# A change to a kernel

A Trainium2 kernel in raw Bass. Each change is traced through the code before it is run; then its result is given, and at the end why.

## The inputs

From the reference program:

~~~python
kernel_name = 'mk_seq_preln_d4_jaxref_r8_82fd76'
~~~

The reference program's inputs, by name, type and shape:

~~~text
L0_attn_x: float32 [2, 1024, 256]
L0_attn_Wq: float32 [256, 256]
L0_attn_bq: float32 [256]
L0_attn_Wk: float32 [256, 256]
L0_attn_bk: float32 [256]
L0_attn_Wv: float32 [256, 256]
L0_attn_bv: float32 [256]
L0_attn_Wo: float32 [256, 256]
L0_attn_bo: float32 [256]
L0_ffn_in_gamma: float32 [256]
L0_ffn_in_beta: float32 [256]
L0_ffn_agg_w: float32 [256, 256]
L0_ffn_agg_b: float32 [256]
L0_ffn_pn_gamma: float32 [256]
L0_ffn_pn_beta: float32 [256]
L0_ffn_d1_w: float32 [256, 1024]
L0_ffn_d1_b: float32 [1024]
L0_ffn_d2_w: float32 [1024, 256]
L0_ffn_d2_b: float32 [256]
L0_ffn_bc_w: float32 [256, 256]
L0_ffn_bc_b: float32 [256]
L0_ffn_gate_w: float32 [256, 256]
L0_ffn_gate_b: float32 [256]
L0_ffn_out_gamma: float32 [256]
L0_ffn_out_beta: float32 [256]
L1_attn_Wq: bfloat16 [4, 256, 256]
L1_attn_bq: bfloat16 [4, 256]
L1_attn_Wk: bfloat16 [4, 256, 256]
L1_attn_bk: bfloat16 [4, 256]
L1_attn_Wv: bfloat16 [4, 256, 256]
L1_attn_bv: bfloat16 [4, 256]
L1_attn_Wo: bfloat16 [4, 256, 256]
L1_attn_bo: bfloat16 [4, 256]
L1_ffn_w_norm: float32 [256]
L1_ffn_w_router: float32 [256, 32]
L1_ffn_w_gate: float32 [32, 256, 176]
L1_ffn_w_up: float32 [32, 256, 176]
L1_ffn_w_down: float32 [32, 176, 256]
L1_ffn_sw_gate: float32 [256, 704]
L1_ffn_sw_up: float32 [256, 704]
L1_ffn_sw_down: float32 [704, 256]
L1_ffn_w_shared_gate: float32 [256, 1]
L2_attn_ln_w: float32 [256]
L2_attn_ln_b: float32 [256]
L2_attn_in_proj_w: float32 [1288, 256]
L2_attn_dt_bias: float32 [8]
L2_attn_A_log: float32 [8]
L2_attn_Dp: float32 [8]
L2_attn_norm_w: float32 [512]
L2_attn_out_proj_w: float32 [256, 512]
L2_attn_fc1_w: float32 [1024, 256]
L2_attn_fc1_b: float32 [1024]
L2_attn_fc2_w: float32 [256, 1024]
L2_attn_fc2_b: float32 [256]
L2_ffn_gate_w: float32 [8, 256]
L2_ffn_expert_gate: float32 [8, 176, 256]
L2_ffn_expert_up: float32 [8, 176, 256]
L2_ffn_expert_down: float32 [8, 256, 176]
L2_ffn_shared_gate: float32 [352, 256]
L2_ffn_shared_up: float32 [352, 256]
L2_ffn_shared_down: float32 [256, 352]
L3_attn_w_qkvz: float32 [8192, 256]
L3_attn_w_ba: float32 [64, 256]
L3_attn_conv_w: float32 [6144, 1, 4]
L3_attn_A_log: float32 [32]
L3_attn_dt_bias: float32 [32]
L3_attn_norm_weight: float32 [64]
L3_attn_w_out: float32 [256, 2048]
L3_ffn_w_gate_up: float32 [2048, 256]
L3_ffn_w_proj: float32 [256, 1024]
~~~

## The kernel

This version passes the check below. Parts that the changes do not touch are left out, as marked.

~~~python
import numpy as np
from contextlib import ExitStack
import concourse.bass as bass
from concourse import mybir
FIRST_STAGE, LAST_STAGE = 0, 7
F32 = mybir.dt.float32
BF16 = mybir.dt.bfloat16
I32 = mybir.dt.int32
U32 = mybir.dt.uint32
ALU = mybir.AluOpType
ACT = mybir.ActivationFunctionType
AX = mybir.AxisListType
P = 128
B, S, H = 2, 1024, 256
T = B * S
# ... lines 16 to 28 left out
        self.ps = es.enter_context(nc.psum_tensor("ps", [P, 8, BANK], F32))
class Phase:
    def __init__(self, core, tag):
        self.core, self.nc, self.tag, self.es, self.sems = core, core.nc, tag, ExitStack(), []
# ... lines 33 to 76 left out
def layer_norm(core, tag):
    nc = core.nc
    with Phase(core, tag) as ph:
# ... lines 80 to 84 left out
        h_ready, turned, copied = ph.sem("h"), ph.sem("turned"), ph.sem("copied")
# ... lines 86 to 125 left out
    nc, ps, hT, dram = core.nc, core.ps, core.hT, core.dram
# ... lines 127 to 447 left out
def thought0(core):
    nc, ps, hT, dram = core.nc, core.ps, core.hT, core.dram
    with Phase(core, "f0") as ph:
# ... lines 451 to 457 left out
        gate = ph.sb("gate", [P, NT, H])
# ... lines 459 to 469 left out
        HALF = NT // B
        ON_POOL = 5
        chain = ps[:, 4, :]
        SUM, VAR, LIN = chain[:, 0:B], ps[:, 5, 0:B], ps[:, 6, 0:MC0 * B].rearrange("p (m b) -> p m b", b=B)
        both = lambda v: v.unsqueeze(2).broadcast_to([P, v.shape[1], B])
        over = lambda v: v.unsqueeze(1).broadcast_to([P, KC, B])
        @block.sync
        def _(sp):
            for dst, name in ((cols, "f0_cols"), (agg, "f0_agg"), (gate_w, "f0_gate_w")):
                sp.dma_start(dst[:], dram[name]).then_inc(load_first, 16)
            for dst, name in ((d1, "f0_d1"), (d2, "f0_d2"), (bc, "f0_bc"), (bc_b, "f0_bc_b"), (gate_b, "f0_row_gate_b"), (out_g, "f0_row_g"), (out_b, "f0_row_b")):
                src = dram[name]
                if name.startswith("f0_row"):
                    src = src.broadcast_to([P, H])
# ... lines 484 to 667 left out
    nc, ps, hT, dram = core.nc, core.ps, core.hT, core.dram
# ... lines 669 to 854 left out
EG = 4
# ... lines 856 to 870 left out
    ps, hT = core.ps, core.hT
# ... lines 872 to 897 left out
def route1(core, rows_in, wv, gidx, sgu, sd, sgate, wgu, wd):
    nc, ps, hT, dram, x1 = core.nc, core.ps, core.hT, core.dram, core.h
    with Phase(core, "r1") as ph:
        wn, wr = ph.sb("wn", [P, H]), ph.sb("wr", [P, KC, E1 + 1])
        before, base = ph.sb("before", [P, P]), ph.sb("base", [P, E1])
# ... lines 903 to 923 left out
        HALF = NT // 2
# ... lines 925 to 979 left out
        def _(pe):
# ... lines 981 to 997 left out
            flat = mask[:].rearrange("p t e -> p (t e)")
# ... lines 999 to 1004 left out
        def _(dve):
# ... lines 1006 to 1036 left out
            flat = lambda v: v.rearrange("p t e -> p (t e)")
# ... lines 1038 to 1079 left out
def expert_rows1(core, rows_in, rows_out, wgu, wd):
    nc, ps, dram = core.nc, core.ps, core.dram
    with Phase(core, "e1") as ph:
# ... lines 1083 to 1087 left out
        turned, xT_ready, gu, silu_ready, hid_ready, down, y_ready = (
            ph.sem(n) for n in ("turned", "xT", "gu", "silu", "hid", "down", "y"))
# ... lines 1090 to 1094 left out
        def _(sp):
            def one(ap, g, dims):
                return ap[bass.ds(g, 1)].rearrange(f"o p {dims} -> (o p) {dims}")
# ... lines 1098 to 1167 left out
    nc, ps = core.nc, core.ps
# ... lines 1169 to 1219 left out
def layout_experts1(a):
    g = lambda n: a["L1_ffn_" + n]
    gate, up = (g(n).reshape(E1 // EG, EG, KC, P, F1).transpose(0, 3, 1, 2, 4) for n in ("w_gate", "w_up"))
# ... lines 1223 to 1243 left out
def affine_norm2(core):
    nc, ps, dram, h = core.nc, core.ps, core.dram, core.h
    with Phase(core, "n2") as ph:
# ... lines 1247 to 1249 left out
        load, stat, aggr, std_ready, own_dve, x_h, centred, scaled, h_ready, turned, copied = (
# ... lines 1251 to 1301 left out
def scan2(core, y):
    nc, ps, hT, dram = core.nc, core.ps, core.hT, core.dram
    with Phase(core, "c2") as ph:
# ... lines 1305 to 1312 left out
        upto, after = ph.sb("upto", [P, P]), ph.sb("after", [P, P])
        identb, notyet = ph.sb("identb", [P, P], BF16), ph.sb("notyet", [P, 4, P], BF16)
        eg, egr, egc = (ph.sb(n, [P, NT, NH2]) for n in ("eg", "egr", "egc"))
        egh = ph.sb("egh", [P, NT, J2])
        xdt, xde, xdp = (ph.sb(n, [P, 2, DI2]) for n in ("xdt", "xde", "xdp"))
        gate = ph.sb("gate", [P, 2, DI2])
# ... lines 1319 to 1373 left out
        def _(pe):
# ... lines 1375 to 1393 left out
            flat = dA[:].rearrange("p t h -> p (t h)")
# ... lines 1395 to 1421 left out
            def outputs(n):
                t, s, b = order[n], n % 2, order[n] // NQ
                cols = slice(t * P, (t + 1) * P)
                if n >= 2:
                    pe.wait_ge(st_r, n - 1)
                if n >= 1:
                    pe.wait_ge(inter_r, n)
                for j in range(J2):
                    last = pe.matmul(ps[:, 6, j * KV2 * HD2:(j + 1) * KV2 * HD2], cT[:, j, cols], st[:, b, j, :, :], start=True, stop=True)
                last.then_inc(interp, 1)
                pe.wait_ge(x_r, 2 * n + 2)
                for g in range(KV2):
                    last = pe.matmul(ps[64 * g:64 * g + 64, 7, 0:J2 * HD2], tok[:, t, P + 64 * g:P + 64 * g + 64],
                                     xde[:, s, g * J2 * HD2:(g + 1) * J2 * HD2], start=True, stop=True)
                last.then_inc(upd, 1)
                pe.wait_ge(m_r, n + 1)
                if n >= 1:
                    pe.wait_ge(y_r, n)
                for h in range(NH2):
                    last = pe.matmul(ps[:, 5, h * HD2:(h + 1) * HD2], dec[:, s, h, :], xdt[:, s, h * HD2:(h + 1) * HD2],
                                     start=True, stop=True)
                last.then_inc(intra, 1)
# ... lines 1444 to 1574 left out
    nc, ps, hT, dram = core.nc, core.ps, core.hT, core.dram
# ... lines 1576 to 1650 left out
    nc, ps, hT, dram = core.nc, core.ps, core.hT, core.dram
# ... lines 1652 to 1663 left out
        (load_r, load, const, logit, ex_in, ex_r, own_dve, w_r, turned, wT_r, gu, silu_r, wsp, hid_r, down, x_added) = (
            ph.sem(n) for n in ("load_r", "load", "const", "logit", "ex_in", "ex", "own_dve", "w", "turned", "wT", "gu", "silu", "wsp",
                                "hid", "down", "x"))
# ... lines 1667 to 1793 left out
def layout_experts2(a):
    g = lambda n: a["L2_ffn_" + n]
    gate = np.concatenate([g("shared_gate"), g("expert_gate").reshape(-1, H)]).T
# ... lines 1797 to 1808 left out
NH3, DK3, CH3 = 32, 64, 64
PAIRS3 = NH3 // 2
TAPS3 = 4
NC3 = S // CH3
HALF = CH3
# ... lines 1814 to 1818 left out
UPTO, AFTER, SUM, BLK = (slice(i * P, (i + 1) * P) for i in range(4))
# ... lines 1820 to 1825 left out
def attention3(core):
    with Phase(core, "d3") as outer:
        ct = outer.sb("const", [P, NCONST3])
        names = ("beta", "gl", "eg", "egr", "gcs")
        beta, gl, eg, egr, gcs = (outer.sb(n, [P, B, PAIRS3, NC3]) for n in names)
        gates3(core, ct, beta, gl, eg, egr, gcs)
        heads3(core, ct, beta, gl, eg, egr, gcs)
def gates3(core, ct, beta, gl, eg, egr, gcs):
    nc, ps, hT, dram = core.nc, core.ps, core.hT, core.dram
    with Phase(core, "b3") as ph:
# ... lines 1836 to 1840 left out
        flat = lambda v: v[:].rearrange("p b i c -> p (b i c)")
# ... lines 1842 to 1903 left out
        def _(dve):
# ... lines 1905 to 1916 left out
            dve.tensor_tensor(flat(egr), flat(eg), flat(gl), ALU.subtract).then_inc(mag_r, 1)
# ... lines 1918 to 1922 left out
            dve.tensor_scalar(flat(gl), flat(eg), -1.0, None, ALU.mult).then_inc(gl_r, 1)
def heads3(core, ct, beta, gl, eg, egr, gcs):
    nc, ps, hT, dram = core.nc, core.ps, core.hT, core.dram
    with Phase(core, "h3") as ph:
# ... lines 1927 to 1929 left out
        compact = lambda name: ph.sb(name, [P, NC3, HALF])
# ... lines 1931 to 1934 left out
        ka = [ph.sb(f"ka{n}", [P, NC3, 2, HALF]) for n in range(2)]
        vk = core.h[:].rearrange("p t n -> p (t n)").rearrange("p (b c a n) -> p b c a n", b=2, c=NC3, a=2)
        gm, dec, xT, mT, wc, u_, pT, st = (compact(n) for n in ("gm", "dec", "xT", "mT", "wc", "u", "pT", "st"))
        y, xx = ph.sb("y", [P, NC3, DB2]), ph.sb("xx", [P, 2, NC3, DB2])
        qe = [ph.sb(f"qe{b}", [P, NC3, HALF]) for b in range(2)]
        nT, sq = compact("nT"), compact("sq")
        o = ph.sb("o", [P, S])
        ssr, sse, rec, bep, kds, sqv = (ph.sb(n, [P, NC3]) for n in ("ssr", "sse", "rec", "bep", "kds", "sqv"))
        ksq = mT
        rs = sq
        sqo = sq[:].rearrange("p c n -> p (c n)")
        DIAG = DB3 * DB3
        gm_flat, wc_flat = (v[:].rearrange("p c n -> p (c n)") for v in (gm, wc))
        nq, nd, xb = gm_flat[:, 0:2 * DIAG], gm_flat[:, 2 * DIAG:3 * DIAG], gm_flat[:, 3 * DIAG:4 * DIAG]
        xm, xmT = wc_flat[:, 0:2 * DIAG], wc_flat[:, 2 * DIAG:4 * DIAG]
# ... lines 1950 to 1960 stand in the diff
        A3, B3, C3, D3 = 0, 2, 4, 6
        GC4, HB = NC3 // 4, BANK // 2
        PROJ = (B3, B3 + 1, A3, A3 + 1, B3 + 1, B3)
# ... lines 1964 to 1970 stand in the diff
        grp = lambda g: slice(GC3 * g, GC3 * (g + 1))
        half = lambda g: slice(BANK * g, BANK * (g + 1))
        quarter = lambda r: slice(32 * r, 32 * r + 32)
        side = lambda r: slice(32 * (r % 2), 32 * (r % 2) + 32)
        cross = lambda h, c: (h + c) % 2
        mask = lambda m: ct[:, m].unsqueeze(1).broadcast_to([P, GC3, HALF])
        flat = lambda v: v.rearrange("p c n -> p (c n)")
        parted = lambda v: v.rearrange("p (j a) n -> p a j n", a=2)
        each = lambda v: v.rearrange("p (j a) -> p a j", a=2)
        turned = lambda n: ps[:, n:n + 2, :].rearrange("p a (j n) -> p a j n", n=HALF)
# ... lines 1981 to 1983 left out
        scal = lambda v, pr, b: v[:, b, at(pr), :].rearrange("p o c -> p (o c)")
        per_chunk = lambda v: v.unsqueeze(2).broadcast_to([P, v.shape[1], HALF])
        by_parity = lambda v: each(v).unsqueeze(3).broadcast_to([P, 2, GC3, HALF])
        tap = lambda pr, kind, n: cw[:, at(pr), kind, n:n + 1].rearrange("p o n -> p (o n)")
        QSCALE = DK3 * 1e-3
        one = lambda r: ct[quarter(r), SUM.start + r // 2 * HALF:SUM.start + r // 2 * HALF + 1].unsqueeze(1).broadcast_to([32, NC3, DB2])
# ... lines 1990 to 2041 left out
        def _(pool):
            def gates(f):
                n, pr, b = f
                pool.wait_ge(xm_d, 2 * n)
                for g in range(2):
                    pool.tensor_tensor(gm[:, grp(g), :], mask(LE), per_chunk(scal(gl, pr, b)[:, grp(g)]), ALU.mult).then_inc(gm_d, 1)
            def scaled(f):
                n, pr, b = f
                for g in range(2):
# ... lines 2051 to 2064 stand in the diff
                for k in range(DB3 - 1):
                    below, left = DB3 - 1 - k, k + 1
                    column = grid(nd)[:, k + 1:DB3, k:k + 1].broadcast_to([P, below, left])
                    row = xb[:, k * DB3:k * DB3 + left].unsqueeze(1).broadcast_to([P, below, left])
                    part = tmp[:, 0:below * left].rearrange("p (i c) -> p i c", c=left)
                    target = grid(xb)[:, k + 1:DB3, 0:left]
                    c.link(pool.tensor_tensor(part, column, row, ALU.mult))
                    c.link(pool.tensor_tensor(target, target, part, ALU.subtract))
                assert c.n == SUBS
            def spread(f, p):
                pool.wait_ge(gm_d, 2 * p[0] + 2) if p else pool.wait_ge(xm_d, 2 * f[0] + 2)
                pool.wait_ge(x_d, 2 * f[0] + 2)
                for r in (1, 3):
                    pool.tensor_tensor(xT[quarter(r), :, side(r)], xx[quarter(r), 1, :, :], one(r), ALU.mult).then_inc(xt_d, 1)
                pool.wait_ge(xt_d, 2 * f[0] + 1 + r // 2)
            def squares(t):
                n, pr, b = t
                for g in range(2):
                    pool.wait_ge(qsq_d, 2 * n + 2)
                    pool.wait_ge(sqo_d, 2 * n + 2)
                    pool.tensor_tensor(sqo[:, half(g)], sqo[:, half(g)], qsq[:, b, half(g)], ALU.add).then_inc(sqa, 1)
            def gated(t):
                n, pr, b = t
                for g in range(2):
                    pool.wait_ge(o_d, 2 * n + 2)
                    pool.wait_ge(zv, 2 * n + g + 1)
                    pool.tensor_tensor(o[:, half(g)], o[:, half(g)], zs[:, b, half(g)], ALU.mult).then_inc(rz, 1)
# ... lines 2092 to 2098 left out
            def start(f, p):
                pool.tensor_copy(identb[:], core.ident[:]).then_inc(const, 1)
                pool.tensor_copy(notyet[:], ct[:, NOTYET].unsqueeze(1).broadcast_to([P, GC3, HALF])).then_inc(const, 1)
                pool.memset(xT[:], 0.0).then_inc(const, 1)
                pool.wait_ge(const, 3)
# ... lines 2104 to 2109 stand in the diff
                spread(f, p)
            def step(t, u, f, p):
                if f:
# ... lines 2113 to 2121 stand in the diff
                if f:
                    spread(f, p)
            def end(t):
# ... lines 2125 to 2128 left out
        def _(pe):
            pe.wait_ge(const, 3)
            def hold(sem, value):
                pe.wait_ge(sem, value)
                pe.nop(nofuse=True)
# ... lines 2134 to 2137 left out
            def little(n, lhsT, rhs, tiles, some=range(NC3)):
                for c in some:
                    for r, to in tiles:
                        last = pe.matmul(ps[quarter(to), n, c * DB2:(c + 1) * DB2], lhsT(r, c), rhs(r, c), start=True, stop=True,
# ... lines 2142 to 2188 left out
            def key_products(f, g):
                for c in range(GC3 * g, GC3 * (g + 1)):
                    for h in range(2):
                        to = cross(h, c)
                        last = pe.matmul(ps[rows(to), KK[g] + c % 2, c % GC3 // 2 * P:(c % GC3 // 2 + 1) * P], cv[rows(h), 0, c * CH3:(c + 1) * CH3],
                                         cv[rows(h), 0:2, c * CH3:(c + 1) * CH3], start=True, stop=True, tile_position=(64 * h, 64 * to))
                last.then_inc(kk, 1)
# ... lines 2196 to 2200 left out
            def out_part(t, k, j):
                n, pr, b = t
                if j == 0:
                    pe.wait_ge(woload, 16 * pr + 16)
                    pe.wait_ge(on_d, 2 * n + k // 2 + 1)
                tile = 2 * k + j
                last = pe.matmul(ps[:, POUT[k], j * H:(j + 1) * H], o[:, tile * P:(tile + 1) * P], wo[:], start=True, stop=True)
                if j == 1:
                    last.then_inc(y_p, 1)
            def project_out(t, k):
                for j in range(2):
                    out_part(t, k, j)
            DIAGONAL, FIRST = [(r, r) for r in range(4)], [(0, 0), (2, 2)]
# ... lines 2214 to 2222 left out
            def inverse_z(f, beside=None):
                hold(y_d, f[0] + 1)
                hold(xd_d, 2 * f[0] + 2)
                for part in range(4):
# ... lines 2227 to 2229 left out
                    one = little(ZB, lambda r, c: xx[quarter(r), 1, c, :], lambda r, c: y[quarter(r), c, :], FIRST, some)
                    two = turned_z(range(GC4 // 2 * part, GC4 // 2 * (part + 1)))
                one.then_inc(xy, 1)
            def turned_z(some):
                return little(ZTB, lambda r, c: y[quarter(r), c, :], lambda r, c: xx[quarter(r), 1, c, :], DIAGONAL, some)
            def inverse_zt(f, beside=None):
                for part in range(2, 4):
                    if beside:
                        beside(part - 2)
                    last = turned_z(range(GC4 * part, GC4 * (part + 1)))
                last.then_inc(xy, 1)
            def inverse_below(f):
                hold(x_d, 2 * f[0] + 1)
                little(BELOWB, lambda r, c: nT[quarter(r), c, side(r + 1)], lambda r, c: xx[quarter(r), 0, c, :], BELOW).then_inc(nx, 1)
            def inverse_above(f):
                hold(x_d, 2 * f[0] + 2)
                hold(y4_d, 2 * f[0] + 2)
                little(ABOVEB, lambda r, c: y[quarter(r), c, :], lambda r, c: xx[quarter(r), 1, c, :], ABOVE).then_inc(tt, 1)
            def start(f, p):
                for m in range(6):
                    if m in (4, 5):
                        pe.wait_ge(ev, 2 if m == 4 else 1)
                    project(f, m)
                hold(ev, 6)
                turn_keys(f)
                decay(f)
# ... lines 2256 to 2262 stand in the diff
                hold(egx, 2)
                turn_values(f)
                pe.wait_ge(at_d, 2)
                for m in range(6):
                    if m == 2:
                        pe.wait_ge(v_ev, 1)
                    if m in (4, 5):
                        pe.wait_ge(ev, 8 if m == 4 else 7)
                    project(p, m)
                hold(ev, 12)
                inverse_y(f)
                inverse_z(f)
                inverse_zt(f)
                inverse_below(f)
                inverse_above(f)
            def key_side(t, u, f):
                n, pr, b = u
                def values_and_keys(g):
                    for c in range(GC3 * g, GC3 * (g + 1)):
                        last = pair(lambda r: ps[r, UW[g] + c % 2, c % GC3 // 2 * P:(c % GC3 // 2 + 1) * P],
                                    lambda r: xT[r, c, :], lambda r: vk[r, b, c, :, :])
                    last.then_inc(uw_p, 1)
                def key_sums(g):
                    hold(w_d, 2 * n + g + 1)
                    hold(u_d, 2 * n + g + 1)
                    for c in range(GC3 * g, GC3 * (g + 1)):
                        for h in range(2):
                            to = cross(h, c)
# ... lines 2291 to 2303 stand in the diff
                hold(v_ev, n + 1)
                if t:
                    hold(s_d, (NC3 - 1) * n)
                values_and_keys(0)
                if f:
# ... lines 2309 to 2320 stand in the diff
                    pe.wait_ge(at_d, 2 * f[0] + 1)
                    decay_upto(f)
                hold(mt_d, 2 * n + 2)
                hold(pt_d, 2 * n + 2)
            def states(t, u, f, p, first, last):
                n, pr, b = u
                def beside(c):
                    if c == 0 and p:
                        pe.wait_ge(at_d, 2 * f[0] + 2)
# ... lines 2330 to 2332 left out
                    if c == 2 and t:
                        pe.wait_ge(egx, 2 * n + 4 if f else 2 * n + 2)
                        mean_square(t)
                    if c == 3:
                        if p:
                            pe.wait_ge(ev, 6 * p[0] + 1)
                        elif f:
                            pe.wait_ge(at_d, 2 * f[0] + 2)
                        project_z(u, 0)
                    if c in (4, 5) and p:
                        if t:
                            pe.wait_ge(lnd, 2 * t[0] + c - 3)
                        else:
                            pe.wait_ge(egx, 2 * f[0] + 2)
                        project(p, c - 2)
                    if c == 6 and t:
                        if p:
                            pe.wait_ge(ev, 6 * p[0] + 2)
                        project_out(t, 0)
# ... lines 2352 to 2386 stand in the diff
                        for h in range(2):
                            own = cross(h, c)
                            last = pe.matmul(ps[rows(h), D3 + c % 2, 0:HALF], ka[b][rows(own), c, 0, :], u_[rows(own), c, :],
# ... lines 2390 to 2392 left out
                    if c % 2 == 1 and c > 1:
                        hold(o_p, NC3 * n + c - 1)
                    for h in range(2):
                        own = cross(h, c)
                        last = pe.matmul(res(h, c), u_[rows(own), c, :], ka[b][rows(own), c, 1, :], start=True, stop=(c == 0),
                                         tile_position=(64 * own, 64 * (1 - h)))
                    if c == 0:
                        last.then_inc(o_p, 1)
                    if c % 2 == 1:
                        last.then_inc(loc, 1)
                def across(c):
                    hold(s_d, (NC3 - 1) * n + c)
                    if c % 2 == 1:
                        hold(loc, GC3 * n + c // 2 + 1)
                    if c < NC3 - 1:
# ... lines 2408 to 2414 left out
                    last.then_inc(o_p, 1)
                res = lambda h, c: ps[rows(1 - h), C3 + c % 2, c // 2 * HALF:(c // 2 + 1) * HALF]
                if first == 0:
                    within(0)
                for c in range(first, last):
                    if c >= 1:
                        across(c)
                    if c < NC3 - 1:
# ... lines 2423 to 2428 left out
            def late(t, u, f, p):
                states(t, u, f, p, CUT, NC3)
            def end(t):
                n = t[0]
                pe.wait_ge(xa, 4 * n + 4)
# ... lines 2434 to 2443 stand in the diff
            start((0, 0, 0), (1, 0, 1))
            first_step = (None, (0, 0, 0), (1, 0, 1), (2, 1, 0))
            early(*first_step)
# ... lines 2447 to 2461 left out
        def _(act):
            act.wait_ge(load, 32)
            def projected(p, m):
# ... lines 2465 to 2467 left out
                src = ps[:, PROJ[m], :]
                if m == 2 and not (isinstance(n, int) and n == 0):
                    act.wait_ge(qe_d, 2 * n)
                    act.wait_ge(qsq_d, 2 * n)
                act.activation(raw[:, kind, half(tb)], src, ACT.Copy)
                act.activation(cv[:, kind, half(tb)], src, ACT.Copy, scale=tap(pr, kind, TAPS3 - 1)).then_inc(ev, 1)
            def gate_logits(u, tb):
                n, pr, b = u
                act.wait_ge(pz, 2 * n + tb + 1)
# ... lines 2477 to 2484 stand in the diff
            def roots(f):
                n = f[0]
                act.wait_ge(sqv_r, 2 * n + 1)
                act.activation(sqv[:], sqv[:], ACT.Exp, scale=0.5).then_inc(sqv_r, 1)
            def decays(f):
                n = f[0]
                act.wait_ge(seg, n + 1)
                for a in range(2):
                    act.activation(parted(dec)[:, a], ps[:, A3 + a, :].rearrange("p (j n) -> p j n", n=HALF), ACT.Exp).then_inc(dec_d, 1)
            def decays_upto(f):
                n, pr, b = f
                for g in range(2):
                    act.wait_ge(eg_p, 2 * n + g + 1)
                    act.activation(flat(qe[b][:, grp(g), :]), ps[:, A3 + g, :], ACT.Exp).then_inc(egx, 1)
            def query_squares(f, h, t=None):
                n, pr, b = f
                if t:
                    act.wait_ge(sqa, 2 * t[0] + 2)
                act.wait_ge(cv_d, 9 * n + 6)
                act.activation(qsq[rows(1 - h), b, :], cv[rows(h), 1, :], ACT.Square, scale=QSCALE).then_inc(qsq_d, 1)
            def compacted(f):
                n, pr, b = f
                act.wait_ge(nt_d, 2 * n + 2)
                for r in range(3):
                    act.activation(y[quarter(r), :, :], nT[quarter(r), :, side(r)], ACT.Copy).then_inc(nc_d, 1)
            def logs(t):
                n = t[0]
                for g in range(2):
                    act.wait_ge(ms_p, 2 * n + g + 1)
                    act.activation(flat(rs[:, grp(g), :]), ps[:, MEAN[g], :], ACT.Ln, bias=ct[:, EPSO]).then_inc(lnd, 1)
            def norms(t):
                n = t[0]
                for g in range(2):
                    act.wait_ge(lnd, 2 * n + g + 1)
                    act.activation(flat(rs[:, grp(g), :]), flat(rs[:, grp(g), :]), ACT.Exp, scale=-0.5).then_inc(rs_d, 1)
            def inverse_pieces(f):
# ... lines 2521 to 2523 left out
                act.activation(y[quarter(1), :, :], small(BELOWB)[quarter(1)], ACT.Copy).then_inc(y4_d, 1)
                act.wait_ge(x_d, 2 * n + 2)
                for r in (0, 2):
                    act.activation(xT[quarter(r), :, side(r)], xx[quarter(r), 1, :, :], ACT.Copy).then_inc(xtx, 1)
                act.wait_ge(tt, n + 1)
                act.activation(xT[quarter(0), :, DB2:HALF], small(ABOVEB)[quarter(0)], ACT.Copy, scale=-1.0).then_inc(xtx, 1)
            def start(f, p):
# ... lines 2531 to 2534 left out
                compacted(f)
# ... lines 2536 to 2543 left out
            def step(t, u, f, p):
                n, pr, b = u
                def parts(g):
# ... lines 2547 to 2566 stand in the diff
                    projected(p, 0)
                if f:
                    query_squares(f, 1, t)
# ... lines 2570 to 2582 left out
                    projected(p, 3)
                gate_logits(u, 1)
                if p:
                    projected(p, 4)
# ... lines 2587 to 2602 stand in the diff
        @block.vector
        def _(dve):
            LINKS = 3
            dve.wait_ge(load, 32)
            def convolve(p, e):
                n, pr, b = p
                kind, back = e // 3, e % 3 + 1
                dve.wait_ge(ev, 6 * n + 2 * kind + 2)
                if back >= 2:
                    dve.wait_ge(cv_d, 9 * n + e)
                d = cv[:, kind, back:S]
                dve.scalar_tensor_tensor(out=d, in0=raw[:, kind, 0:S - back], scalar=tap(pr, kind, TAPS3 - 1 - back), in1=d,
                                         op0=ALU.mult, op1=ALU.add).then_inc(cv_d, 1)
# ... lines 2616 to 2622 stand in the diff
                c.link(dve.reciprocal(rec[:], sse[:]))
# ... lines 2624 to 2631 stand in the diff
                dve.wait_ge(sqv_r, 2 * n + 2)
                dve.tensor_tensor(parted(vk[:, b, :, 0, :]), turned(A3), by_parity(sqv[:]), ALU.mult).then_inc(v_ev, 1)
            def decayed(f, g):
                n, pr, b = f
                src = wide(KK[g])
                dve.wait_ge(kk, 2 * n + g + 1)
                dve.wait_ge(db_d, 2 * n + g + 1)
                dve.tensor_tensor(parted(nT[:, grp(g), :]), src[:, :, :, 0, :], parted(dec[:, grp(g), :]), ALU.mult).then_inc(nt_d, 1)
            def decayed_pairs(f, g):
                n, pr, b = f
                src = wide(KK[g])
                dve.tensor_tensor(parted(ka[b][:, grp(g), 1, :]), src[:, :, :, 1, :], parted(dec[:, grp(g), :]), ALU.mult).then_inc(at_d, 1)
            def diagonals(f):
                n = f[0]
                dve.wait_ge(nc_d, 3 * (n + 1))
                dve.wait_ge(nc3_d, n + 1)
                dve.wait_ge(eg_p, 2 * (n + 1))
                dve.transpose(nq, blocks(y[:])).then_inc(nq_d, 1)
            def gather(f):
                n = f[0]
                halves = nq.rearrange("p (i x c) -> p i x c", x=2, c=DB3)
                dve.wait_ge(nq_d, n + 1)
                dve.scalar_tensor_tensor(out=grid(nd), in0=halves[:, :, 0, :], scalar=ct[:, SIDE3.start:SIDE3.start + 1],
                                         in1=halves[:, :, 1, :], op0=ALU.mult, op1=ALU.add).then_inc(nd_d, 1)
            def decayed_queries(f):
                n, pr, b = f
                for g in range(2):
                    dve.wait_ge(cv_d, 9 * n + 6)
                    dve.wait_ge(egx, 2 * n + g + 1)
                    dve.tensor_tensor(flat(qe[b][:, grp(g), :]), flat(qe[b][:, grp(g), :]), cv[:, 1, half(g)], ALU.mult).then_inc(qe_d, 1)
# ... lines 2662 to 2664 left out
            def gate(t, g):
                n = t[0]
                dve.wait_ge(rs_d, 2 * n + g + 1)
                dve.wait_ge(rz, 2 * n + g + 1)
                dve.scalar_tensor_tensor(out=o[:, half(g)], in0=o[:, half(g)], scalar=nw[:, 0:1], in1=flat(rs[:, grp(g), :]),
                                         op0=ALU.mult, op1=ALU.mult).then_inc(on_d, 1)
            def add(t, k):
                n, pr, b = t
                dve.wait_ge(y_p, 4 * n + k + 1)
                xs = core.x[:, NQ * b + 2 * k:NQ * b + 2 * k + 2, :]
                dve.tensor_tensor(xs, ps[:, POUT[k], :].rearrange("p (t n) -> p t n", t=2), xs, ALU.add).then_inc(xa, 1)
            def masked(f):
                dve.wait_ge(nx, 2 * f[0] + 1)
                dve.tensor_tensor(y[:], small(YB), ct[:, MLO].unsqueeze(1).broadcast_to([P, NC3, DB2]), ALU.mult).then_inc(y_d, 1)
            def refined(f, k):
                dve.wait_ge(xy, 2 * f[0] + k + 1)
                dve.tensor_tensor(xx[:, k], xx[:, k], small((ZB, ZTB)[k]), ALU.subtract).then_inc(x_d, 1)
            def below(f):
                dve.wait_ge(nx, 2 * f[0] + 2)
                dve.tensor_scalar(y[quarter(3), :, :], small(BELOWB)[quarter(3)], 1.0, None, ALU.mult).then_inc(y4_d, 1)
            def above(f):
                dve.wait_ge(tt, f[0] + 1)
                dve.tensor_scalar(xT[quarter(2), :, DB2:HALF], small(ABOVEB)[quarter(2)], -1.0, None, ALU.mult).then_inc(xtx, 1)
            def start(f, p):
                dve.sem_inc(xa, 4)
                for e in range(9):
                    convolve(f, e)
# ... lines 2692 to 2697 left out
                diagonals(f)
                gather(f)
                for e in range(6):
                    convolve(p, e)
# ... lines 2702 to 2704 left out
                for k in range(2):
                    refined(f, k)
                below(f)
                above(f)
# ... lines 2709 to 2724 stand in the diff
                        last = dve.tensor_copy(st[:, 1, :], ps[:, D3, 0:HALF])
                    else:
# ... lines 2727 to 2765 stand in the diff
                for k in range(4):
                    add(t, k)
            run(dve, start, step, end)
def layout_attention3(a):
# ... lines 2770 to 2780 left out
    same = (r[:, None] // CH3) == (r[None, :] // CH3)
# ... lines 2782 to 2785 left out
    p, q = (r % CH3)[:, None], np.arange(HALF)[None, :]
# ... lines 2787 to 2807 left out
        self.core = core
# ... lines 2809 to 2814 left out
        core.t3_q = core.nc.dram_tensor("t3_q", [P, W3], BF16).ap()
# ... lines 2816 to 2856 left out
def turn3(core, wgu, wp, hp):
    nc, ps = core.nc, core.ps
    NG = NGU3 * H
    PIECES = 3
    with Phase(core, "q3") as ph:
# ... lines 2862 to 2864 left out
        idb, turned, copied, split = (ph.sem(n) for n in ("idb", "turned", "copied", "split"))
# ... lines 2866 to 2912 left out
    nc, ps = core.nc, core.ps
# ... lines 2914 to 3015 left out
        core = Core(nc, es, dram)
# ... lines 3017 to 3023 left out
def kernel(**inputs):
# ... lines 3025 to 3034 left out
    for name, v in arrays.items():
        sent[f"in_{name}"] = np.ascontiguousarray(v)
        dram[name] = nc.dram_tensor(f"in_{name}", v.shape, _mybir.dt.from_np(v.dtype), kind="ExternalInput").ap()
    dram["out"] = nc.dram_tensor("out_x", (P, NT, H), _mybir.dt.float32, kind="ExternalOutput").ap()
# ... lines 3039 to 3041 left out
~~~

## The check

Each version is built for the chip and then run in the instruction-level simulator with its race detector on. The run must end, and the outputs must be finite and agree with the reference within bounds. A version can fail by a data race, a semaphore race, a deadlock, NaN or inf, wrong values, a read of memory that it has not written, or a refusal by the build. The simulator fills memory that was never written with NaN and refuses most reads of bytes that still belong to an earlier tile.

## Change 1, to the kernel above

~~~diff
--- before.py
+++ after.py
@@ -1950,11 +1950,11 @@
         tmp = ph.sb("tmp", [P, DIAG // 4])
         grid = lambda v: v.rearrange("p (i c) -> p i c", c=DB3)
         names = ("load", "wkload", "wqload", "wvload", "wzload", "woload", "const", "proj", "ev", "pz", "zv", "cvd", "gmd", "trk", "trv", "ksqd", "own", "ssed",
-                 "sqvr", "bepd", "kdd", "kev", "vev", "seg", "decd", "dbd", "egp", "egx", "qed", "qsqd", "kk", "ntd", "atd",
+                 "sqvr", "bepd", "kev", "vev", "seg", "decd", "dbd", "egp", "egx", "qed", "qsqd", "kk", "ntd", "atd",
                  "ncd", "nc3d", "xtd", "nqd", "ndd", "sub", "xmd", "xdd", "nx", "yd", "y4d", "xy", "xd", "tt", "xtx", "uwp", "wd", "ud", "wk", "mtd", "ptd",
                  "sp", "sd", "loc", "op", "od", "sqod", "sqa", "msp", "lnd", "rsd", "rz", "ond", "yp", "xa")
         (load, wkload, wqload, wvload, wzload, woload, const, proj, ev, pz, zv, cv_d, gm_d, trk, trv, ksq_d, own, sse_d,
-         sqv_r, bep_d, kd_d, k_ev, v_ev, seg, dec_d, db_d, eg_p, egx, qe_d, qsq_d, kk, nt_d, at_d,
+         sqv_r, bep_d, k_ev, v_ev, seg, dec_d, db_d, eg_p, egx, qe_d, qsq_d, kk, nt_d, at_d,
          nc_d, nc3_d, xt_d, nq_d, nd_d, sub, xm_d, xd_d, nx, y_d, y4_d, xy, x_d, tt, xtx, uw_p, w_d, u_d, wk, mt_d, pt_d,
          s_p, s_d, loc, o_p, o_d, sqo_d, sqa, ms_p, lnd, rs_d, rz, on_d, y_p, xa) = (ph.sem(n) for n in names)
         block = ph.block()
@@ -1964,7 +1964,7 @@
         GATE = (B3, B3)
         YB, ZB, ZTB, BELOWB, ABOVEB = B3, A3 + 1, B3 + 1, A3 + 1, D3 + 1
         MEAN = (A3, A3 + 1)
-        POUT = (B3 + 1, A3, A3, B3)
+        POUT = (B3 + 1, B3 + 1, A3, A3)
         UW = (D3, C3)
         KK = (A3, B3)
         rows = lambda h: slice(64 * h, 64 * h + 64)
@@ -2051,14 +2051,16 @@
                     pool.wait_ge(bep_d, n + 1)
                     pool.wait_ge(dec_d, 2 * n + 2)
                     pool.tensor_tensor(dec[:, grp(g), :], dec[:, grp(g), :], per_chunk(bep[:, grp(g)]), ALU.mult).then_inc(db_d, 1)
-            def solve(f, t=None):
+            def last_quarter(f, t=None):
+                n = f[0]
+                pool.wait_ge(sqa, 2 * t[0] + 2) if t else pool.wait_ge(db_d, 2 * n + 2)
+                pool.wait_ge(nt_d, 2 * n + 2)
+                pool.tensor_tensor(y[quarter(3), :, :], nT[quarter(3), :, side(3)], one(3), ALU.mult).then_inc(nc3_d, 1)
+                pool.wait_ge(nc3_d, n + 1)
+            def solve(f):
                 n = f[0]
                 c = Chain(pool, sub, SUBS * n)
                 eye = ct[:, EYE3]
-                pool.wait_ge(rz, 2 * t[0] + 2) if t else pool.wait_ge(db_d, 2 * n + 2)
-                pool.wait_ge(nt_d, 2 * n + 2)
-                pool.tensor_tensor(y[quarter(3), :, :], nT[quarter(3), :, side(3)], one(3), ALU.mult).then_inc(nc3_d, 1)
-                pool.wait_ge(nc3_d, n + 1)
                 pool.wait_ge(eg_p, 2 * n + 2)
                 c.link(pool.tensor_tensor(xb, eye, eye, ALU.mult))
                 pool.wait_ge(nd_d, n + 1)
@@ -2104,6 +2106,7 @@
                 for g in range(2):
                     pool.tensor_tensor(gm[:, grp(g), :], mask(LE), per_chunk(scal(gl, f[1], f[2])[:, grp(g)]), ALU.mult).then_inc(gm_d, 1)
                 scaled(f)
+                last_quarter(f)
                 solve(f)
                 sided(f)
                 gates(p)
@@ -2113,9 +2116,12 @@
                     scaled(f)
                 if t:
                     squares(t)
+                if f:
+                    last_quarter(f, t)
+                if t:
                     gated(t)
                 if f:
-                    solve(f, t)
+                    solve(f)
                     sided(f)
                 if p:
                     gates(p)
@@ -2256,7 +2262,7 @@
                 hold(cv_d, 6)
                 hold(dec_d, 2)
                 key_products(f, 0)
-                hold(k_ev, 1)
+                hold(k_ev, 3)
                 key_products(f, 1)
                 hold(at_d, 1)
                 decay_upto(f)
@@ -2291,13 +2297,13 @@
                             last = pe.matmul(ps[rows(to), UW[g] + c % 2, c % GC3 // 2 * P:(c % GC3 // 2 + 1) * P], wc[rows(h), c, :],
                                              ka[b][rows(h), c, :, :], start=True, stop=True, tile_position=(64 * h, 64 * to))
                     last.then_inc(wk, 1)
-                if t:
-                    hold(xa, 4 * n)
                 if f:
                     hold(ev, 6 * f[0] + 6)
                     hold(x_d, 2 * n + 2)
                     turn_keys(f)
                     hold(y4_d, 2 * n + 2)
+                    if t:
+                        hold(xa, 4 * n)
                     decay(f)
                 hold(xtx, 4 * n + 4)
                 hold(xt_d, 2 * n + 2)
@@ -2309,12 +2315,12 @@
                     hold(cv_d, 9 * f[0] + 6)
                     hold(dec_d, 2 * f[0] + 2)
                     key_products(f, 0)
-                if f:
-                    hold(k_ev, f[0] + 1)
-                    key_products(f, 1)
                 if t:
                     hold(sqo_d, 2 * n)
                 values_and_keys(1)
+                if f:
+                    hold(k_ev, 3 * f[0] + 3)
+                    key_products(f, 1)
                 key_sums(0)
                 key_sums(1)
                 if f:
@@ -2352,35 +2358,37 @@
                     if c == 7:
                         pe.wait_ge(zv, 2 * n + 1)
                         project_z(u, 1)
-                    if c == 8 and f:
+                    if c == 8 and t:
+                        pe.wait_ge(xa, 4 * n + 1)
+                        project_out(t, 1)
+                    if c == 9 and f:
                         hold(ev, 6 * p[0] + 4) if p else hold(lnd, 2 * t[0] + 2)
                         turn_values(f)
-                    if c == 9 and f:
+                    if c == 10 and f:
                         if p:
-                            pe.wait_ge(xa, 4 * n + 1) if t else pe.wait_ge(ev, 6 * p[0] + 2)
+                            pe.wait_ge(xa, 4 * n + 2) if t else pe.wait_ge(ev, 6 * p[0] + 2)
                         hold(zv, 2 * n + 2)
                         inverse_y(f, (lambda k: project(p, 4, k)) if p else None)
-                    if c == 10 and t:
+                    if c == 11 and t:
                         pe.wait_ge(v_ev, f[0] + 1) if f else pe.wait_ge(lnd, 2 * t[0] + 2)
-                        project_out(t, 1)
-                    if c == 11 and f:
+                        project_out(t, 2)
+                    if c == 12 and f:
                         hold(v_ev, f[0] + 1)
-                        hold(ev, 6 * p[0] + 5) if p else hold(xa, 4 * n + 1)
+                        hold(ev, 6 * p[0] + 5) if p else hold(xa, 4 * n + 2)
                         inverse_z(f, (lambda k: project(p, 5, k)) if p else None)
-                    if c == 12:
+                    if c == 13:
                         if t:
-                            pe.wait_ge(xa, 4 * n + 2)
+                            pe.wait_ge(xa, 4 * n + 3)
                         if f:
-                            inverse_zt(f, (lambda k: out_part(t, 2, k)) if t else None)
+                            inverse_zt(f, (lambda k: out_part(t, 3, 0) if k == 0 else None) if t else None)
                         elif t:
-                            project_out(t, 2)
-                    if c == 13:
+                            out_part(t, 3, 0)
+                    if c == 14:
                         if f:
                             inverse_below(f)
                         if t:
-                            pe.wait_ge(ev, 6 * p[0] + 6) if p else pe.wait_ge(zv, 2 * n + 2)
-                            project_out(t, 3)
-                    if c == 14 and f:
+                            out_part(t, 3, 1)
+                    if c == 15 and f:
                         inverse_above(f)
                 def within(c):
                     if c < NC3 - 1:
@@ -2434,10 +2442,10 @@
                 pe.wait_ge(zv, 2 * n + 2)
                 mean_square(t)
                 for k in range(4):
-                    if k == 1:
+                    if k in (1, 3):
+                        pe.wait_ge(xa, 4 * n + 4 + k)
+                    if k == 2:
                         pe.wait_ge(lnd, 2 * n + 2)
-                    if k == 2:
-                        pe.wait_ge(xa, 4 * n + 6)
                     project_out(t, k)
                 pe.wait_ge(xa, 4 * UNITS3 + 4)
             last = PAIRS3 - 1
@@ -2477,8 +2485,9 @@
                 act.activation(zs[:, b, half(tb)], ps[:, GATE[tb], :], ACT.Sigmoid).then_inc(zv, 1)
             def key_squares(f):
                 n = f[0]
-                act.wait_ge(trk, n + 1)
-                act.activation(flat(ksq[:]), ps[:, B3:B3 + 2, :].rearrange("p a n -> p (a n)"), ACT.Square).then_inc(ksq_d, 1)
+                for a in range(2):
+                    act.wait_ge(k_ev, 3 * n + 1) if a else act.wait_ge(trk, n + 1)
+                    act.activation(flat(ksq[:])[:, half(a)], ps[:, B3 + a, :], ACT.Square).then_inc(ksq_d, 1)
             def root_logs(f):
                 act.wait_ge(sse_d, f[0] + 1)
                 act.activation(sqv[:], sse[:], ACT.Ln).then_inc(sqv_r, 1)
@@ -2547,20 +2556,23 @@
                     act.wait_ge(uw_p, 2 * n + g + 1)
                     act.activation(parted(wc[:, grp(g), :]), wide(UW[g])[:, :, :, 1, :], ACT.Copy).then_inc(w_d, 1)
                     act.activation(parted(u_[:, grp(g), :]), wide(UW[g])[:, :, :, 0, :], ACT.Copy).then_inc(u_d, 1)
+                if t:
+                    outputs(t, 0)
                 if f:
                     key_squares(f)
+                if t:
+                    outputs(t, 1)
+                if f:
                     decays(f)
-                if t:
-                    outputs(t)
                 parts(0)
                 parts(1)
                 if f:
+                    compacted(f)
                     act.wait_ge(sse_d, f[0] + 1)
                 for g in range(2):
                     act.wait_ge(wk, 2 * n + g + 1)
                     act.activation(parted(mT[:, grp(g), :]), wide(UW[g])[:, :, :, 0, :], ACT.Copy).then_inc(mt_d, 1)
                 if f:
-                    compacted(f)
                     decays_upto(f)
                     query_squares(f, 0, t)
                 if p:
@@ -2587,16 +2599,16 @@
                     projected(p, 5)
                 if f:
                     inverse_pieces(f)
-            def outputs(t):
+            def outputs(t, a):
                 n = t[0]
                 chunks = lambda v, a: v.rearrange("p (j a n) -> p a j n", a=2, n=CH3)[:, a]
-                for a in range(2):
-                    act.wait_ge(o_p, NC3 * n + NC3)
-                    src = ps[:, C3 + a, :].rearrange("p (j n) -> p j n", n=CH3)
-                    act.activation(chunks(o[:], a), src, ACT.Copy).then_inc(o_d, 1)
-                    act.activation(chunks(sqo, a), src, ACT.Square).then_inc(sqo_d, 1)
+                act.wait_ge(o_p, NC3 * n + NC3)
+                src = ps[:, C3 + a, :].rearrange("p (j n) -> p j n", n=CH3)
+                act.activation(chunks(o[:], a), src, ACT.Copy).then_inc(o_d, 1)
+                act.activation(chunks(sqo, a), src, ACT.Square).then_inc(sqo_d, 1)
             def end(t):
-                outputs(t)
+                outputs(t, 0)
+                outputs(t, 1)
                 logs(t)
                 norms(t)
             run(act, start, step, end)
@@ -2616,7 +2628,10 @@
             def keys(f):
                 n, pr, b = f
                 c = Chain(dve, own, LINKS * n)
-                dve.wait_ge(ksq_d, n + 1)
+                for a in (1, 0):
+                    dve.wait_ge(trk, n + 1) if a else dve.wait_ge(ksq_d, 2 * n + 1)
+                    dve.tensor_tensor(parted(vk[:, b, :, 1, :])[:, a], turned(B3)[:, a], by_parity(scal(eg, pr, b))[:, a], ALU.mult).then_inc(k_ev, 1)
+                dve.wait_ge(ksq_d, 2 * n + 2)
                 c.link(dve.tensor_reduce(each(ssr[:]), flat(ksq[:]).rearrange("p (a j n) -> p a j n", a=2, n=HALF), AX.X, ALU.add))
                 dve.tensor_scalar(sse[:], ssr[:], 1e-6, None, ALU.add).then_inc(sse_d, 1)
                 dve.wait_ge(sse_d, n + 1)
@@ -2624,8 +2639,7 @@
                 dve.tensor_tensor(bep[:], rec[:], scal(beta, pr, b), ALU.mult).then_inc(bep_d, 1)
                 dve.wait_ge(bep_d, n + 1)
                 c.link(dve.tensor_tensor(kds[:], bep[:], scal(egr, pr, b), ALU.mult))
-                dve.tensor_tensor(parted(ka[b][:, :, 0, :]), turned(B3), by_parity(kds[:]), ALU.mult).then_inc(kd_d, 1)
-                dve.tensor_tensor(parted(vk[:, b, :, 1, :]), turned(B3), by_parity(scal(eg, pr, b)), ALU.mult).then_inc(k_ev, 1)
+                dve.tensor_tensor(parted(ka[b][:, :, 0, :]), turned(B3), by_parity(kds[:]), ALU.mult).then_inc(k_ev, 1)
             def values(f):
                 n, pr, b = f
                 dve.wait_ge(trv, n + 1)
@@ -2709,16 +2723,19 @@
             def step(t, u, f, p):
                 n, pr, b = u
                 if f:
-                    convolve(f, 6)
                     keys(f)
                     decayed(f, 0)
                     decayed_pairs(f, 0)
+                    convolve(f, 6)
                     decayed(f, 1)
                     decayed_pairs(f, 1)
                 for g in range(2):
                     dve.wait_ge(mt_d, 2 * n + g + 1)
                     dve.wait_ge(qe_d, 2 * n + g + 1)
                     dve.tensor_tensor(parted(pT[:, grp(g), :]), wide(UW[g])[:, :, :, 1, :], parted(qe[b][:, grp(g), :]), ALU.add).then_inc(pt_d, 1)
+                if f:
+                    diagonals(f)
+                    gather(f)
                 for q in range(NC3 - 1):
                     dve.wait_ge(s_p, (NC3 - 1) * n + q + 1)
                     if q == 0:
@@ -2727,39 +2744,34 @@
                         last = dve.scalar_tensor_tensor(out=st[:, q + 1, :], in0=st[:, q, :], scalar=scal(gcs, pr, b)[:, q:q + 1],
                                                         in1=ps[:, D3 + q % 2, 0:HALF], op0=ALU.mult, op1=ALU.add)
                     last.then_inc(s_d, 1)
-                    if f and q == 0:
-                        diagonals(f)
-                        gather(f)
                     if f and q == 1:
                         decayed_queries(f)
                     if f and q in (2, 3):
                         convolve(f, q + 5)
-                    if t and q == 5:
-                        gate(t, 0)
+                    if t and q in (5, 6):
+                        gate(t, q - 5)
                     if t and q == 7:
                         add(t, 0)
-                    if f and q == 8:
+                    if t and q == 9:
+                        add(t, 1)
+                    if f and q == 9:
                         for k in range(2):
                             scatter(f, k)
-                    if f and q == 9:
+                    if f and q == 10:
                         values(f)
-                    if f and q == 10:
+                    if f and q == 11:
                         masked(f)
-                    if t and q == 11:
-                        add(t, 1)
-                        gate(t, 1)
-                    if f and q in (12, 13):
-                        refined(f, q - 12)
-                    if f and q == 13:
-                        below(f)
-                    if t and q in (13, 14):
-                        add(t, q - 11)
-                    if p and q in (4, 6, 7, 10, 12):
-                        convolve(p, (4, 6, 7, 10, 12).index(q))
+                    if t and q == 12:
+                        add(t, 2)
+                    if f and q in (13, 14):
+                        refined(f, q - 13)
+                    if p and q in (4, 6, 7, 8, 10, 12):
+                        convolve(p, (4, 6, 7, 8, 10, 12).index(q))
                 if f:
+                    below(f)
                     above(f)
-                if p:
-                    convolve(p, 5)
+                if t:
+                    add(t, 3)
             def end(t):
                 for g in range(2):
                     gate(t, g)
~~~

### Trace

1. Hunks in order.
- Names: `kdd`/`kd_d` leaves both lists.
- `POUT` (B3+1,A3,A3,B3) becomes (B3+1,B3+1,A3,A3).
- Pool: `last_quarter` is split out of `solve`; in a step it runs between `squares` and `gated`.
- PE start: `hold(k_ev, 3)`.
- `key_side`: `hold(xa, 4 * n)` moves under `if f`, after `turn_keys`; `key_products(f, 1)` moves after `values_and_keys(1)` with `3 * f[0] + 3`.
- `beside`: projections and inverse stages shift to c = 8 to 15.
- PE `end`: new `xa` waits.
- ACT: `key_squares` per bank; `outputs(t, a)` split; `compacted` earlier.
- DVE: `keys` reordered; `diagonals`/`gather` before the q loop; gate, add, scatter, refine, below and convolve slots moved.

2. Names. The two lists lose the same position, between `bepd` and `kev`, so unpacking matches. The printed users of `kd_d` are gone. `solve` keeps its own `n`. Unprinted lines cannot be checked for `kd_d`.

3. `keys` against `key_squares`, f[0]=0. ACT waits `trk` 1 and reads bank B3; DVE a=1 waits `trk` 1 and reads B3+1. ACT a=1 waits `k_ev` 1, posted when DVE has left B3+1. DVE a=0 waits `ksq_d` 1, posted when ACT has left B3. Next, ACT reads B3+1 while DVE reads B3. The Trainium skill's PSUM page makes a ScalarE read with a VectorE read of one bank and quadrant a collision; here the two are always on different banks. The reduce and the `ka` write come after `ksq_d` 2, so both banks are free of ACT. For n=5 the values are 16, 11 and 12. `k_ev` gains 3 per unit, so 3 and `3 * f[0] + 3` name the last DVE read. The slices `parted(...)[:, a]`, `turned(B3)[:, a]` and `by_parity(...)[:, a]` are all [P, GC3, HALF]. There are still three links, equal to LINKS.

4. Does the early write of `vk[:, b, :, 1, :]` meet a reader? f has the other batch than u, so the last reader is t's `values_and_keys`, issued on PE before `turn_keys(f)`. Matmuls complete in program order, so `trk` closes it. The same holds for `ksq` = mT, whose last readers are the previous unit's matmuls.

5. Early-step waits, for cycles. PE: turn_keys, decay, values 0, products 0, `hold(sqo_d, 2 * n)`, values 1, products 1, sums. ACT: outputs 0, key_squares, outputs 1, decays, parts, compacted, mT copies. `sqo_d` needs key_squares to end, which needs `k_ev` 3f+1, which needs only `trk`. `compacted` needs `nt_d` 2f+2, from products 1 on PE before `key_sums`; products 1 needs `k_ev` 3f+3, which needs no later PE work. No cycle. The `y` written by `compacted` and `last_quarter` was last read by PE before this `kk`, so `nt_d` orders it.

6. `diagonals` before the q loop needs `nc_d`, `nc3_d` and `eg_p` 2f+2. `decay_upto(f)` is in `key_side` behind `at_d` 2f+1, before the holds on `mt_d` and `pt_d`; DVE posts `at_d` and `pt_d` earlier. Pool reaches `nc3_d` through `squares(t)`, fed by `outputs(t, ...)`. `eg_p` also says PE has finished with `gm`, whose space `nq` takes. `solve` loses its `rz` wait, but `gated` touches `o` and `zs`, not solve's buffers.

7. Banks through the states, all of t,u,f,p present.
- B3+1: project(p,1); out 0 at c=6 after `ev` 6p+2; out 1 at c=8 after `xa` 4n+1; project(p,4) at c=10 after `xa` 4n+2; ZTB at c=12 after `ev` 6p+5.
- A3: turn_values at c=9 after `ev` 6p+4; out 2 at c=11 after `v_ev`; out 3 at c=13 and 14 after `xa` 4n+3.
- B3: gate logits, then YB at c=10 after `zv` 2n+2, then project(p,5) after `y_d`.
- A3+1: ZB after `v_ev`, BELOWB after `x_d` 2f+1.

Every reuse follows its evacuation. Splitting out 3 is harmless: the two halves fill disjoint columns and each has start=True, which clears bits rather than data; `y_p` rises only at j=1.

8. Is turn_keys safe before `hold(xa, 4 * n)`? It writes B3 and B3+1. The previous step's outputs in B3+1 were awaited before project(p,4) there, then ZTB is covered by `x_d` 2n+2 and B3 by `ev` 6f+6. A3, holding outputs 2 and 3, is first rewritten by `decay`, after the hold. With f absent the hold vanishes: `mean_square(t)` writes A3 at c=2. `add(t',3)` is earlier on DVE than the `pt_d` instructions, and `hold(pt_d, 2 * n + 2)` precedes the states; the VectorE queue is strict FIFO as the skill's PSUM page has it, and a started VectorE instruction normally follows the previous pipe flush. That closes the read as far as in-order DVE completion holds; the chain uses the later instruction's completion increment.

9. q loop against c. `across(c)` needs `s_d` for q=c-1, which is posted before that q's extras. gate at q=5,6 feeds c=6,8,11; add 0 at q=7 feeds c=8; add 1 and scatter at q=9 feed c=10; values at q=10 follows turn_values at c=9; masked at q=11 follows c=10 and feeds c=12; add 2 at q=12 follows c=11 and feeds c=13; refined 0 at q=13 follows c=12 and feeds c=14; refined 1 at q=14 follows c=13. After the loop, `below` follows c=14 and feeds c=15, `above` follows c=15, add 3 follows c=14. This takes the state matmul for c+1 to be issued by trip c, which the call `within(0)` before the loop suggests. No circular wait.

10. Does `beside(15)` run? The loop reaches NC3-1 = 15, but the call stands in lines left out. If it were confined to c < 15, `tt` would not rise in the steps and `above` would hang there. This stays a risk, not a finding. At c=15 `hold(s_d, ...+15)` has passed, so D3+1 is free for ABOVEB.

11. Convolutions. The slots give e=0..5 at q=4,6,7,8,10,12, after f's 7 and 8 at q=2,3, and 6 now before the loop. `cv_d` keeps its order: f 6,7,8, then p 0..5. e=3 at q=8 needs `ev` 6p+4, whose project(p,3) is at c=5.

12. `o` reuse: out 3 at c=14 precedes the last `o_p` increment in `across(15)`, and `outputs` waits for `o_p` NC3*n+NC3. Closed.

13. Edges. First step, t absent: c=10 waits `ev` 6p+2, and out parts are skipped. No p: c=12 holds `xa` 4n+2 for B3+1. `end`: `xa` starts at 4n+4; k=1 waits 4n+5, k=3 waits 4n+7, and k=2 waits `lnd` before A3. All match adds 0 and 0 to 2.

14. Weighing. No printed line leaves an unordered access or an unmet wait. The riskiest new access is the paired reading of B3 and B3+1 by ACT and DVE, closed by `act.wait_ge(k_ev, 3 * n + 1)` and `dve.wait_ge(ksq_d, 2 * n + 1)`. Remaining doubt sits on the unprinted call of `beside` and on the A3 reuse in the last step. The forecast is that the version passes.

Verdict before the run: it passes the check (chance of passing: 80 in 100).

### Result

The version passed the check. It also gave the right result on a Trainium2 chip.

## Why change 1 passed

A near version failed with a data race:

~~~text
PsumBankConflict: PSUM bank conflict (core 0): DVE READ(ps) and the earlier Activation READ(ps) both use PSUM bank 2, partitions 0-31, and nothing orders them: the earlier instruction is Activation instruction #860 and engine DVE is only synchronized with Activation instructions through #859.
Prior Instruction I-18635 : ACT Activation wait:S[h3_trk]>=1 out=[dt.float32@h3_mT_set:[[1024, 128], [1, 1024]]] in=[dt.float32@ps_set+1024:[[4096, 128], [1, 1024]], 0, 1, 0] func=ActivationFunctionType.Square  update:S[h3_ksqd]++1
[cut]
~~~

From that version to this one:

~~~diff
--- before.py
+++ after.py
@@ -2263,5 +2263,5 @@
                 hold(dec_d, 2)
                 key_products(f, 0)
-                hold(k_ev, 2)
+                hold(k_ev, 3)
                 key_products(f, 1)
                 hold(at_d, 1)
@@ -2320,5 +2320,5 @@
                 values_and_keys(1)
                 if f:
-                    hold(k_ev, 2 * f[0] + 2)
+                    hold(k_ev, 3 * f[0] + 3)
                     key_products(f, 1)
                 key_sums(0)
@@ -2486,6 +2486,7 @@
             def key_squares(f):
                 n = f[0]
-                act.wait_ge(trk, n + 1)
-                act.activation(flat(ksq[:]), ps[:, B3:B3 + 2, :].rearrange("p a n -> p (a n)"), ACT.Square).then_inc(ksq_d, 1)
+                for a in range(2):
+                    act.wait_ge(k_ev, 3 * n + 1) if a else act.wait_ge(trk, n + 1)
+                    act.activation(flat(ksq[:])[:, half(a)], ps[:, B3 + a, :], ACT.Square).then_inc(ksq_d, 1)
             def root_logs(f):
                 act.wait_ge(sse_d, f[0] + 1)
@@ -2602,5 +2603,5 @@
                 n = t[0]
                 chunks = lambda v, a: v.rearrange("p (j a n) -> p a j n", a=2, n=CH3)[:, a]
-                act.wait_ge(o_p, NC3 * n + NC3 - 1 + a)
+                act.wait_ge(o_p, NC3 * n + NC3)
                 src = ps[:, C3 + a, :].rearrange("p (j n) -> p j n", n=CH3)
                 act.activation(chunks(o[:], a), src, ACT.Copy).then_inc(o_d, 1)
@@ -2628,7 +2629,8 @@
                 n, pr, b = f
                 c = Chain(dve, own, LINKS * n)
-                dve.wait_ge(trk, n + 1)
-                dve.tensor_tensor(parted(vk[:, b, :, 1, :]), turned(B3), by_parity(scal(eg, pr, b)), ALU.mult).then_inc(k_ev, 1)
-                dve.wait_ge(ksq_d, n + 1)
+                for a in (1, 0):
+                    dve.wait_ge(trk, n + 1) if a else dve.wait_ge(ksq_d, 2 * n + 1)
+                    dve.tensor_tensor(parted(vk[:, b, :, 1, :])[:, a], turned(B3)[:, a], by_parity(scal(eg, pr, b))[:, a], ALU.mult).then_inc(k_ev, 1)
+                dve.wait_ge(ksq_d, 2 * n + 2)
                 c.link(dve.tensor_reduce(each(ssr[:]), flat(ksq[:]).rearrange("p (a j n) -> p a j n", a=2, n=HALF), AX.X, ALU.add))
                 dve.tensor_scalar(sse[:], ssr[:], 1e-6, None, ALU.add).then_inc(sse_d, 1)
~~~

The easiest place to break is the early `k_ev` multiply in `keys`. It now reads `turned(B3)` on VectorE in the same window as the Square reads of those banks on ScalarE.

The near version shows this. Its Square waited only `trk` and read 1024 elements from `ps_set+1024`. With 512 fp32 values per bank, those are banks 2 and 3 (`B3` = 2). Its DVE multiply also waited only `trk`. The message names Activation #860 and a DVE read of bank 2, partitions 0-31, with DVE synchronized only through #859. It does not print the DVE instruction, but that multiply is the only `ps` read in `keys` ahead of the wait on `ksq_d, n + 1`, which this Square posts, so the message fits it and no later read there.

The rule is in the message and the skill's PSUM page: two engines on one bank and quadrant collide, read against read included.

This version splits both readers by bank and crosses them. DVE takes `B3 + 1` first, and ACT waits `k_ev, 3 * n + 1` before reading it. ACT takes `B3` first, and DVE waits `ksq_d, 2 * n + 1` before reading that. The reduce and the `ka` multiply follow `ksq_d, 2 * n + 2`. With three increments per unit, PE's `hold(k_ev, 3)` and `3 * f[0] + 3` wait for the last DVE read. The diff also changes the `o_p` wait in `outputs`, which has no part in the fault that the message reports.

In the kernel before the change, both multiplies stood after `dve.wait_ge(ksq_d, n + 1)`, which kept the engines apart.

The trace in hindsight. Step 3 decided it: it found the pair the near version failed on and closed it with the right waits, 16, 11 and 12 at n=5. Step 10 rested on the left-out call of `beside`, and step 9 partly on left-out lines (`within`, and `inverse_y`'s use of the scattered data). The pass settles that the run ends, so `beside(15)` does issue `inverse_above`. It also settles for the checker step 2's doubt about other users of `kd_d` and step 8's about `A3` without the moved `xa` hold. The chip run gave the right result too; no chip run of the near version is shown.

To carry over. When a PSUM read moves ahead of the wait that kept it behind another engine's read, check each bank for a wait in one direction, reads against reads included. Where one multiply is split in two, recount every wait on its semaphore.
